# A change to a kernel

A Trainium2 kernel in raw Bass. Each change is traced through the code before it is run; then its result is given, and at the end why.

## The inputs

The reference program's inputs, by name, type and shape:

~~~text
x: float32 [8, 512, 512]
ctx_1024: float32 [8, 120, 512]
mask_Bx1xSxS2_ik1: int32 [8, 1, 512, 120]
L0_xattn_wq: float32 [512, 512]
L0_xattn_bq: float32 [512]
L0_xattn_wk: float32 [512, 512]
L0_xattn_bk: float32 [512]
L0_xattn_wv: float32 [512, 512]
L0_xattn_bv: float32 [512]
L0_xattn_wo: float32 [512, 512]
L0_xattn_bo: float32 [512]
L0_ffn_w1: float32 [2048, 512]
L0_ffn_b1: float32 [2048]
L0_ffn_w2: float32 [512, 2048]
L0_ffn_b2: float32 [512]
~~~

## The kernel

This version passes the check below. Parts that the changes do not touch are left out, as marked.

~~~python
from contextlib import ExitStack
import concourse.bass as bass
from concourse import mybir
ALU = mybir.AluOpType
ACT = mybir.ActivationFunctionType
F32 = mybir.dt.float32
F32R = mybir.dt.float32r
BF16 = mybir.dt.bfloat16
I32 = mybir.dt.int32
U8 = mybir.dt.uint8
AX_X = mybir.AxisListType.X
P = 128
# ... lines 13 to 20 left out
def xattn_bitffn_kernel(nc, x, ctx_in, mask, wq, bq, wk, bk, wv, bv, wo, bo, w1, b1, w2, b2, out):
    NB, S, D = x.shape
    S2 = ctx_in.shape[1]
    F = w1.shape[0]
    HD = 32
    HG = P // HD
    G = D // P
    T = S // P
    KD = D // P
    KF = F // P
    U = G * T
    CH = 512
    FC = F // CH
    GK = HG * S2
    SCALE = float(HD) ** -0.5
    assert S == CH and D == CH and GK <= CH and T == G and FC == 4 and KF == 16 and NB > 2
# ... lines 37 to 42 left out
    QR = 6
    TURNS, PROJ, MASK_AT, HIDE_AT, X_AT, CTX_AT, STATS_AT, LN1_AT = {}, {2: ("v", 0, 0)}, {}, {}, {}, {}, {}, {}
    for b in range(1, NB):
# ... lines 46 to 54 left out
        for u, (kind, k) in turns.items():
            TURNS[base + u] = (kind, b, k)
        for u, (kind, g) in proj.items():
            PROJ[base + u] = (kind, b, g)
# ... lines 59 to 80 left out
    YT = [("c", 0, 0), ("x", 0, 0), ("x", 0, 1), ("x", 0, 2), ("x", 0, 3), ("k", 0, 0)]
    FIRST = len(YT)
    AJ = [("k", 0, 0)] + [("q", 0, g) for g in range(G)]
    Y = [("x", 0, 0), ("k", 0, 0)]
    for n in range(NU):
# ... lines 86 to 95 left out
        if n in TURNS:
            YT.append(TURNS[n])
            Y.append(TURNS[n])
# ... lines 99 to 103 left out
    YT_N = {use: i for i, use in enumerate(YT)}
    AJ_N = {use: i for i, use in enumerate(AJ)}
    Y_N = {use: i for i, use in enumerate(Y)}
    YT_ACT = {use: i for i, use in enumerate(use for use in YT if use[0] != "k")}
    AJ_ACT = {use: i for i, use in enumerate(use for use in AJ if use[0] in ("q", "k", "o"))}
    with ExitStack() as stack:
        def sb(name, shape, dt=F32):
            return stack.enter_context(nc.sbuf_tensor(name, shape, dt))
        def psum(name, shape, dt=F32):
            return stack.enter_context(nc.psum_tensor(name, shape, dt))
        def sem(name):
            return stack.enter_context(nc.semaphore(name))
        ident = sb("ident", [P, P])
        neg_half = sb("neg_half", [P, T])
        masked_c = sb("masked_c", [P, 1])
        bq_col = sb("bq_col", [P, G])
        bk_col = sb("bk_col", [P, G])
        bv_row = sb("bv_row", [S2, D])
        bo_row = sb("bo_row", [P, D])
        b1_row = sb("b1_row", [P, F])
        b2_row = sb("b2_row", [P, D])
        wq_h = sb("wq_h", [P, KD, D], F32R)
# ... lines 126 to 132 stand in the diff
        w_abs = sb("w_abs", [P, 2, 4])
        w_mean = sb("w_mean", [P, 2])
        w_inv = sb("w_inv", [P, 2])
        w_deq = sb("w_deq", [P, 2])
        xn = sb("xn", [P, T, D])
        xnT_h = sb("xnT_h", [P, KD, S], F32R)
        xnT_l = sb("xnT_l", [P, KD, S], F32R)
        ctx_k = sb("ctx_k", [P, D])
# ... lines 141 to 154 stand in the diff
        bn1 = sb("bn1", [P, T, 6])
        mv1 = sb("mv1", [P, T, 2])
        ln1 = sb("ln1", [P, 3, T])
        x2 = sb("x2", [P, XR, D])
        yw = sb("yw", [P, 2, D])
        bn2 = sb("bn2", [P, T, 6])
        mv2 = sb("mv2", [P, T, 2])
        yq = sb("yq", [P, 6, T])
        y_deq = sb("y_deq", [P, 8])
        q_x = sb("q_x", [P, 2, D], BF16)
        q_xT = sb("q_xT", [P, 3, KD, P], BF16)
        hid = sb("hid", [P, 2, F])
        hs = sb("hs", [P, 7, T])
        h_deq = sb("h_deq", [P, T])
        q_h = sb("q_h", [P, F], BF16)
        q_hT = sb("q_hT", [P, 2, KF, P], BF16)
        ones = q_xT[:, 0, 0:2].rearrange("p k q -> p (k q)").bitcast(F32)
        mask0_in = yw[:].rearrange("p a d -> p (a d)").bitcast(I32)[:, 0:T * S2].rearrange("p (t c) -> p t c", t=T)
        stage = x2[:, 0:T].rearrange("p t d -> p (t d)")
        q_h_tail = xn[:, 0:2].rearrange("p t d -> p (t d)").bitcast(BF16)
        sq_tail = xn[:, 2:4].rearrange("p t d -> p (t d)").bitcast(BF16)
        ps_s = [psum(f"ps_s{i}", [P, CH]) for i in range(HG)]
        ps_t = psum("ps_t", [P, CH])
# ... lines 178 to 188 stand in the diff
        names += [f"piece{p}_in" for p in range(8)] + [f"first{t}_in" for t in range(T)]
        names += [f"res{i}_in" for i in range(XR)] + [f"out{i}" for i in range(XR)]
        names += [f"qxT{i}_in" for i in range(3)] + [f"qhT{i}_in" for i in range(2)]
        s = {n: sem(n) for n in names}
        def wait(eng, name, count):
            if count > 0:
                eng.wait_ge(s[name], count)
        x_v = x.rearrange("b (t p) d -> b p t d", p=P)
        xt_v = x.rearrange("b (t p) d -> b t p d", p=P)
        mask_v = mask.rearrange("b o (t p) k -> (b o) p t k", p=P)
        out_v = out.rearrange("b (t p) d -> b t p d", p=P)
        w1_v = w1.rearrange("(j c p) d -> j p c d", p=P, c=KF // 4)
# ... lines 201 to 206 stand in the diff
        Z0 = NU - UP0
        def y_bank(k):
            return ps_t if k >= NT - 4 and k % 2 == 0 else ps_y
        def rounded(k):
            return q_h_tail if k >= NT - 4 and k % 2 else q_h[:]
        def z_bank(j):
            return (ps_z, ps_s[0], ps_s[1])[(j - Z0) % 3] if j > Z0 else ps_z
        def turn_bank(use):
            i = YT_N[use]
            return (ps_t, ps_y, ps_z, ps_s[1], ps_s[2], ps_y)[i] if i < FIRST else ps_y
        def q_bank(a, g):
            return (ps_a, ps_s[3], ps_s[1], ps_s[2])[g] if a == 0 else ps_a
        def k_bank(a):
            return ps_t if a == 0 else ps_a
        def ready(p):
            if p in ROUND_DVE:
                return "w_ready_dve", ROUND_DVE.index(p) + 1
            return "w_ready_pool", ROUND_POOL.index(p) + 1
        block = stack.enter_context(nc.Block())
        @block.sync
        def _(sp):
            def load_piece(p):
                m, j = divmod(p, 4)
                if m == 0:
                    dst, src = piece_buf[p].rearrange("p (c d) -> p c d", d=D), w1_v[j]
                else:
                    dst, src = piece_buf[p], w2_v[j]
                sp.dma_start(dst, src).then_inc(s[f"piece{p}_in"], 16)
            def load_residual(k):
                b, t = divmod(k, T)
                if k == 2:
                    sp.wait_ge(s["wT_full"], 4 * (TURN.index(5) + 1))
                wait(sp, f"out{x2_at(k)}", 16 * (k // XR))
                sp.dma_start(x2[:, x2_at(k)], xt_v[b, t]).then_inc(s[f"res{x2_at(k)}_in"], 16)
            def turn_x(k):
                wait(sp, "qx_ready", k + 1)
                wait(sp, "z_full", FC * (k - 2))
                sp.dma_start_transpose(q_xT[:, k % 3], q_x[:, k % 2]).then_inc(s[f"qxT{k % 3}_in"], 16)
            def turn_h(k):
                if k == NT - 1:
                    sp.wait_ge(s["qh_last"], 1)
                else:
                    wait(sp, "qh_ready", k + 1)
                wait(sp, "y_full", k - 1)
                sp.dma_start_transpose(q_hT[:, k % 2], rounded(k)).then_inc(s[f"qhT{k % 2}_in"], 16)
            def store(k):
                b, t = divmod(k, T)
                wait(sp, "y_evac", k + 1)
                sp.dma_start(out_v[b, t], x2[:, x2_at(k)]).then_inc(s[f"out{x2_at(k)}"], 16)
            def slot(n):
                if n == 2:
                    sp.wait_ge(s["wT_full"], 4)
                    load_piece(6)
                if n == 3:
                    sp.wait_ge(s["wT_full"], 8)
                    load_piece(7)
                if n == 4:
                    sp.wait_ge(s["wo_split"], 1)
# ... lines 265 to 272 left out
                if k is not None:
                    load_residual(k)
                k = tile_at(n, QH0)
                if k is not None:
                    turn_h(k)
                if n in MASK_AT:
                    b = MASK_AT[n]
                    wait(sp, "turn_full", YT_N[("k", b, 0)] + 1)
                    sp.dma_start(mask_in, mask_v[b]).then_inc(s["mask_in"], 16)
                if n in X_AT:
                    b = X_AT[n]
                    wait(sp, "turn_full", YT_N[("x", b - 1, 3)] + 1)
                    sp.dma_start(xn[:], x_v[b]).then_inc(s["x_in"], 16)
                if n in CTX_AT:
                    b = CTX_AT[n]
                    wait(sp, "hidden_ready", b)
                    sp.dma_start(ctx_s, ctx_in[b]).then_inc(s["ctx_in"], 16)
            for t in range(T):
                sp.dma_start(xn[:, t], xt_v[0, t]).then_inc(s[f"first{t}_in"], 16)
# ... lines 292 to 298 stand in the diff
            sp.dma_start(wv_s[:], wv.rearrange("(k p) n -> p k n", p=P)).then_inc(s["wv_in"], 16)
            wait(sp, "turn_full", YT_N[("x", 0, 3)] + 1)
            sp.dma_start(xn[:], x_v[1]).then_inc(s["x_in"], 16)
            wait(sp, "turn_full", YT_N[("k", 0, 0)] + 1)
            sp.dma_start(ctx_s, ctx_in[1]).then_inc(s["ctx_in"], 16)
            sp.wait_ge(s["wq_split"], 1)
# ... lines 305 to 310 stand in the diff
                             ).then_inc(s["bias_in"], 16)
            for n in range(NU):
                slot(n)
            turn_x(29)
            store(26)
            turn_x(30)
            turn_h(28)
            turn_x(31)
            store(27)
            turn_h(29)
            turn_h(30)
            store(28)
            turn_h(31)
            for k in range(29, NT):
                store(k)
            for i in range(XR):
                wait(sp, f"out{i}", 16 * len(range((i - 4) % XR, NT, XR)))
        @block.tensor
        def _(pe):
            def wait_free(use):
                kind, a, k = use
                if kind == "x":
                    wait(pe, "xT_low", KD * a + k + 1)
# ... lines 334 to 340 stand in the diff
                    wait(pe, "y_evac", a + 1)
            def turn_free(use):
                if YT_N[use] >= FIRST or use[0] == "k":
                    wait_free(Y[Y_N[use] - 1])
                return turn_bank(use)
            def a_bank(use):
                i = AJ_N[use]
                if i >= 1:
                    kind, a, g = AJ[i - 1]
                    if kind == "w":
                        wait(pe, "x2_ready", a + 1)
                    elif kind == "o":
                        wait(pe, "oT_low", a + 1)
                    elif kind == "v":
                        wait(pe, "v_ready", a + 1)
                    else:
                        wait(pe, "a_evac", AJ_ACT[AJ[i - 1]] + 1)
                return ps_a
            def product3(bank, k, kinds):
                for i, (w, m) in enumerate(kinds):
                    last = nc.tensor.matmul(bank, w, m, start=(k == 0 and i == 0), stop=(k == KD - 1 and i == 2))
                return last
            def turn_xn(a, k):
                bank = turn_free(("x", a, k))
                wait(pe, "xn_ready", T * (a + 1))
                for t in range(T):
                    last = nc.tensor.transpose(bank[:, t * P:(t + 1) * P], xn[:, t, k * P:(k + 1) * P], ident[:])
                last.then_inc(s["turn_full"], 1)
            def turn_ctx(a):
                bank = turn_free(("c", a, 0))
                wait(pe, "ctx_in", 16 * (a + 1))
                for k in range(KD):
                    last = nc.tensor.transpose(bank[:, k * S2:(k + 1) * S2], ctx_s[:, k * P:(k + 1) * P],
                                               ident[0:S2, 0:S2])
                last.then_inc(s["turn_full"], 1)
            def turn_keys(a):
                bank = turn_free(("k", a, 0))
                wait(pe, "a_evac", AJ_ACT[("k", a, 0)] + 1)
                for g in range(G):
                    last = nc.tensor.transpose(bank[:, g * S2:(g + 1) * S2], ctx_s[:, g * P:(g + 1) * P],
                                               ident[0:S2, 0:S2])
# ... lines 382 to 390 stand in the diff
                if g == 0:
                    wait(pe, "xT_low", KD * (a + 1))
                for k in range(KD):
                    wh, wl = wq_h[:, k, g * P:(g + 1) * P], wq_l[:, k, g * P:(g + 1) * P]
                    last = product3(bank[:], k, ((wh, xnT_h[:, k]), (wh, xnT_l[:, k]), (wl, xnT_h[:, k])))
                last.then_inc(s["a_full"], 1)
            def scores(k):
                a = k // T
                wait(pe, "keyT_ready", a + 1)
                if k % T == 0:
                    wait(pe, "a_evac", AJ_ACT[("q", a, G - 1)] + 1)
                wait(pe, "exp_done", G * k)
                for g in range(G):
                    for i in range(HG):
                        rows = slice(i * HD, (i + 1) * HD)
                        last = nc.tensor.matmul(ps_s[i][:, g * S2:(g + 1) * S2], qT[rows, k % QR, g],
                                                keyT[rows, a % 2, g], start=True, stop=True)
                last.then_inc(s["sc_full"], 1)
            def turn_probs(n):
                if n == 0:
                    wait(pe, "a_evac", AJ_ACT[("k", 0, 0)] + 1)
                wait(pe, "p_evac", n)
                wait(pe, "prob_ready", n + 1)
                for g in range(G):
                    last = nc.tensor.transpose(ps_t[0:S2, g * P:(g + 1) * P], prob[:, n % 3, g * S2:(g + 1) * S2],
                                               ident[:])
                last.then_inc(s["p_full"], 1)
            def attend(k):
                a = k // T
                bank = a_bank(("o", k, 0))
                wait(pe, "v_ready", a + 1)
                wait(pe, "p_evac", G * k + HG)
                for g in range(G):
                    for i in range(HG):
                        h = g * HG + i
                        last = nc.tensor.matmul(bank[i * HD:(i + 1) * HD, g * P:(g + 1) * P],
                                                v_s[:, a % 2, h * HD:(h + 1) * HD], probT[0:S2, i, g],
                                                start=True, stop=True)
                last.then_inc(s["a_full"], 1)
            def project_out(k):
                bank = a_bank(("w", k, 0))
# ... lines 432 to 438 stand in the diff
                j = FC * k + c
                if j == 0:
                    pe.wait_ge(s["wT_act"], 16)
                    pe.wait_ge(s["wT_dve"], 8)
                if j <= Z0:
                    wait(pe, "z_evac", j)
                else:
                    wait(pe, "z_evac", j - 2)
                    if j <= Z0 + 2:
                        pe.wait_ge(s["exp_done"], NU)
                if c == 0:
                    wait(pe, f"qxT{k % 3}_in", 16 * (k // 3 + 1))
                bank = z_bank(j)
                for i in range(KD):
                    last = nc.tensor.matmul(bank[:], q_xT[:, k % 3, i], w1T[:, i, c * CH:(c + 1) * CH],
                                            start=(i == 0), stop=(i == KD - 1))
                last.then_inc(s["z_full"], 1)
            def ffn_down(k, half):
                if half == 0:
# ... lines 458 to 461 left out
                    else:
                        wait(pe, "p_evac", NU)
                        wait(pe, "y_evac", k - 1)
                    wait(pe, f"qhT{k % 2}_in", 16 * (k // 2 + 1))
                for f in range(8 * half, 8 * half + 8):
                    last = nc.tensor.matmul(y_bank(k)[:], q_hT[:, k % 2, f], w2T[:, f], start=(f == 0), stop=(f == KF - 1))
                if half == 1:
                    last.then_inc(s["y_full"], 1)
            def total_weights(m):
                pe.wait_ge(s["abs_act"], 2 * (m + 1))
                pe.wait_ge(s["abs_dve"], 2 * (m + 1))
                wait(pe, "xT_low", 2)
                wait(pe, "wT_act", 8 * m)
                nc.tensor.matmul(ps_z[:, 0:4], ones, w_abs[:, m], start=True, stop=True).then_inc(s["w_sum"], 1)
            def turn_piece(j, quarters):
                p = TURN[j]
                wait(pe, *ready(p))
                for q in quarters:
                    if q % 2 == 0:
                        wait(pe, "wT_act", 2 * j + q // 2)
                        bank = ps_z
                    else:
                        wait_free(Y[Y_N[("m", j, q)] - 1])
                        bank = ps_y
                    for c in range(4):
                        col = c * D + q * P if p < 4 else (4 * q + c) * P
                        last = nc.tensor.transpose(bank[:, c * P:(c + 1) * P], piece_buf[p][:, col:col + P], ident[:])
                    last.then_inc(s["wT_full"], 1)
            def slot(n):
                if n >= LAG:
                    turn_probs(n - LAG)
                k = tile_at(n, ATT0)
                if k is not None:
                    attend(k)
                if n == TOTAL_AT:
                    total_weights(1)
                if n in TURN_AT:
                    turn_piece(TURN_AT.index(n), (0, 1))
                if n >= UP0:
                    ffn_up((n - UP0) // FC, (n - UP0) % FC)
                if n % G == 0:
                    scores(n // G)
                if n in PROJ:
# ... lines 505 to 514 stand in the diff
                if n in TURN_AT:
                    turn_piece(TURN_AT.index(n), (2, 3))
                if n in TURNS:
                    kind, b, k = TURNS[n]
                    if kind == "x":
                        turn_xn(b, k)
                    elif kind == "c":
                        turn_ctx(b)
                    else:
                        turn_keys(b)
                for half in range(2):
                    k = tile_at(n, DOWN0 + half)
                    if k is not None:
                        ffn_down(k, half)
            def keep_busy(times):
                for _ in range(times):
                    nc.tensor.transpose(ps_s[0][:, 0:P], ident[:], ident[:])
            def first_q(w, m, i):
                for k in range(KD):
                    last = nc.tensor.matmul(ps_a[:], w[:, k, 0:P], m[:, k], start=(i == 0 and k == 0),
                                            stop=(i == 2 and k == KD - 1))
                return last
            pe.wait_ge(s["consts_pool"], 2)
            keep_busy(40)
            turn_ctx(0)
            keep_busy(12)
            for k in range(KD):
                turn_xn(0, k)
            pe.wait_ge(s["wq_high"], 1)
            wait(pe, "turn_evac", YT_ACT[("x", 0, 3)] + 1)
            first_q(wq_h, xnT_h, 0)
# ... lines 546 to 552 stand in the diff
            for g in range(1, G):
                project_q(0, g)
            total_weights(0)
            for n in range(NU):
                slot(n)
            turn_probs(NU - 3)
            ffn_up(28, 2)
            ffn_up(28, 3)
            project_out(30)
            turn_probs(NU - 2)
            ffn_up(29, 0)
            turn_probs(NU - 1)
            ffn_down(27, 0)
            attend(31)
            ffn_up(29, 1)
            project_out(31)
            ffn_up(29, 2)
            ffn_up(29, 3)
            ffn_down(27, 1)
            for c in range(FC):
                ffn_up(30, c)
            for c in range(FC):
                ffn_up(31, c)
            for k in range(28, NT):
                for half in range(2):
                    ffn_down(k, half)
        @block.scalar
        def _(act):
            def evac_turn(use):
                kind, a, k = use
                wait(act, "turn_full", YT_N[use] + 1)
                bank = turn_bank(use)
# ... lines 585 to 592 stand in the diff
                    wait(act, "a_full", AJ_N[("o", k - 1, 0)] + 1)
                wait(act, "p_full", n + 1)
                nc.scalar.copy(probT[0:S2, i], ps_t[0:S2, :].rearrange("p (g q) -> p g q", g=G)
                               ).then_inc(s["p_evac"], 1)
            def evac_q(a, g):
                wait(act, "a_full", AJ_N[("q", a, g)] + 1)
                first = T * a % QR
                whole = min(T, QR - first)
                last = nc.scalar.activation(qT[:, first:first + whole, g],
                                            q_bank(a, g)[:, 0:whole * P].rearrange("p (t q) -> p t q", q=P),
                                            ACT.Identity, bias=bq_col[:, g:g + 1], scale=SCALE)
                if whole < T:
                    last = nc.scalar.activation(qT[:, 0:T - whole, g],
                                                ps_a[:, whole * P:CH].rearrange("p (t q) -> p t q", q=P),
                                                ACT.Identity, bias=bq_col[:, g:g + 1], scale=SCALE)
# ... lines 608 to 614 stand in the diff
            def exps(n):
                wait(act, "sc_max", n + 1)
                wait(act, "p_full", n - 2)
                for g in range(G):
                    last = nc.scalar.activation(prob[:, n % 3, g * S2:(g + 1) * S2],
                                                ps_s[n % HG][:, g * S2:(g + 1) * S2], ACT.Exp,
                                                bias=nmax[:, n % 4, g:g + 1], accum_out=psums[:, n % 4, g:g + 1])
                last.then_inc(s["exp_done"], 1)
            def gelu(k):
                wait(act, "z_evac", FC * (k + 1))
                nc.scalar.activation(hid[:, k % 2], hid[:, k % 2], ACT.Gelu).then_inc(s["gelu_done"], 1)
            def square_h(k):
                wait(act, "gelu_done", k + 1)
                if k >= NT - 4:
                    wait(act, "sq_done", k)
                elif k > 0:
                    wait(act, f"qhT{(k - 1) % 2}_in", 16 * ((k - 1) // 2 + 1))
                nc.scalar.activation(sq_tail if k >= NT - 4 else q_h[:], hid[:, k % 2], ACT.Square, accum_out=hs[:, 0, k % T:k % T + 1]
                                     ).then_inc(s["sq_done"], 1)
# ... lines 634 to 648 left out
            def slot(n):
                if n - 1 in TURN_AT:
                    evac_piece(TURN_AT.index(n - 1), 2)
                if n - 1 in PROJ and PROJ[n - 1][0] == "k" and n % G != 3:
                    evac_keys(PROJ[n - 1][1])
                if n - 1 in PROJ and PROJ[n - 1][0] == "q" and n % G != 3:
                    evac_q(*PROJ[n - 1][1:])
                if n - 1 in TURNS and TURNS[n - 1][0] != "k":
                    evac_turn(TURNS[n - 1])
# ... lines 658 to 666 left out
                if n == 3:
                    act.wait_ge(s["wo_in"], 16)
                    nc.scalar.copy(wo_h[:], stage.rearrange("p (k n) -> p k n", k=KD)).then_inc(s["wo_high"], 1)
                if n in PROJ and PROJ[n][0] == "k" and n % G == 2:
                    evac_keys(PROJ[n][1])
                if n in PROJ and PROJ[n][0] == "q" and n % G == 2:
# ... lines 673 to 685 left out
            for k in range(KD):
# ... lines 687 to 693 left out
            evac_q(0, 2)
            evac_q(0, 3)
            for n in range(NU):
                slot(n)
            exps(NU - 1)
            evac_probs(NU - 3)
            evac_probs(NU - 2)
            gelu(28)
            evac_probs(NU - 1)
            evac_o(31)
            square_h(28)
            for k in range(29, NT):
                gelu(k)
                square_h(k)
        @block.vector
        def _(dve):
            v = nc.vector
            def xT_low(a, k):
# ... lines 712 to 721 stand in the diff
                wait(dve, "a_full", AJ_N[("v", a, 0)] + 1)
                v.tensor_tensor(v_s[:, a % 2], ps_a[0:S2, :], bv_row[:], ALU.add).then_inc(s["v_ready"], 1)
            def add_bk(a):
                wait(dve, "turn_full", YT_N[("k", a, 0)] + 1)
                v.tensor_tensor(keyT[:, a % 2],
                                turn_bank(("k", a, 0))[:, 0:G * S2].rearrange("p (g c) -> p g c", g=G),
                                bk_col[:].unsqueeze(2).to_broadcast([P, G, S2]), ALU.add
                                ).then_inc(s["keyT_ready"], 1)
            def ln1_stats(a, t):
                if a == 0:
                    dve.wait_ge(s[f"first{t}_in"], 16)
                else:
                    wait(dve, "x_in", 16 * a)
                v.bn_stats(out=bn1[:, t], in_=xn[:, t]).then_inc(s["ln1_part"], 1)
                wait(dve, "ln1_part", T * a + t + 1)
                v.bn_aggr(out=mv1[:, t], in_=bn1[:, t]).then_inc(s["ln1_stats"], 1)
            def hide(a, src):
                wait(dve, "mask_in", 16 * (a + 1))
                v.tensor_scalar(hidden_key[:, a % 2], src, 0.0, None, ALU.is_equal).then_inc(s["hidden_ready"], 1)
            def softmax_max(n):
                k, i = divmod(n, G)
                sc = ps_s[i][:, 0:GK].rearrange("p (g c) -> p g c", g=G)
# ... lines 744 to 746 left out
                v.copy_predicated(sc, hidden_key[:, k // T % 2, k % T].unsqueeze(1).to_broadcast([P, G, S2]),
                                  masked_c[:].unsqueeze(2).to_broadcast([P, G, S2])).then_inc(s["sc_masked"], 1)
# ... lines 749 to 754 left out
            def residual(k):
                wait(dve, "xres_ready", k + 1)
                wait(dve, "a_full", AJ_N[("w", k, 0)] + 1)
                v.tensor_tensor(x2[:, x2_at(k)], ps_a[:], x2[:, x2_at(k)], ALU.add).then_inc(s["x2_ready"], 1)
# ... lines 759 to 764 left out
            def ln2_scales(k):
# ... lines 766 to 768 left out
                v.tensor_scalar(yw[:, k % 2], x2[:, x2_at(k)], mv2[:, t, 0:1], None, ALU.subtract
# ... lines 770 to 811 left out
            def weight_scales(m):
# ... lines 813 to 816 left out
                v.tensor_scalar(w_mean[:, m:m + 1], w_mean[:, m:m + 1], 1.0 / (D * F), QUANT_FLOOR, ALU.mult, ALU.max
# ... lines 818 to 837 left out
            def evac_piece(j, q):
                m, r = divmod(TURN[j], 4)
                dve.wait_ge(s["wT_full"], 4 * j + q + 1)
                if m == 0:
                    dst, src = w1T[:, q, r * CH:(r + 1) * CH], ps_y[:]
                else:
                    dst = w2T[:, 4 * q:4 * q + 4, r * P:(r + 1) * P]
                    src = ps_y[:].rearrange("p (c d) -> p c d", c=4)
                v.tensor_scalar(dst, src, -MAGIC, None, ALU.add).then_inc(s["wT_dve"], 1)
            def slot(n):
                k = tile_at(n, RES0)
                if k is not None:
                    residual(k)
                if n > 1:
                    invert_sums(n - 2)
                k = tile_at(n, LOW0)
                if k is not None and (n in PROJ or n not in TURNS):
                    oT_low(k)
                k = tile_at(n, YOUT0)
                if k is not None:
                    evac_down(k)
                k = tile_at(n, LOW0)
                if k is not None and n not in PROJ and n in TURNS:
                    oT_low(k)
                if n - 1 in TURN_AT:
                    evac_piece(TURN_AT.index(n - 1), 3)
                if n - 1 in PROJ and PROJ[n - 1][0] == "v":
                    add_bv(PROJ[n - 1][1])
                if n - 1 in TURNS and TURNS[n - 1][0] == "k":
# ... lines 867 to 872 stand in the diff
                    weight_scales(1)
                if n >= UP0:
                    evac_up((n - UP0) // FC, (n - UP0) % FC)
                if n in TURN_AT:
                    evac_piece(TURN_AT.index(n), 1)
                if n % G == 0:
                    softmax_max(n)
                if n in ROUND_DVE_AT:
                    round_piece(ROUND_DVE_AT[n])
                if n == 3:
                    dve.wait_ge(s["wo_high"], 1)
                    v.tensor_tensor(wo_l[:], stage.rearrange("p (k n) -> p k n", k=KD), wo_h[:].bitcast(F32),
                                    ALU.subtract).then_inc(s["wo_split"], 1)
                if n in SUM_DVE_AT:
                    sum_abs(SUM_DVE_AT[n])
                k = tile_at(n, ABS0)
                if k is not None:
                    h_scale(k)
                k = tile_at(n, LN20)
# ... lines 892 to 896 left out
                if n in HIDE_AT:
                    hide(HIDE_AT[n], mask_in)
                if n in STATS_AT:
                    b, tiles = STATS_AT[n]
                    for t in tiles:
                        ln1_stats(b, t)
            v.memset(masked_c[:], MASKED_SCORE).then_inc(s["consts_dve"], 1)
            for t in range(T):
                ln1_stats(0, t)
            for half in range(2):
                dve.wait_ge(s["ln1_math"], 3 * half + 3)
                for t in (2 * half, 2 * half + 1):
                    v.tensor_scalar(xn[:, t], xn[:, t], ln1[:, 2, t:t + 1], ln1[:, 1, t:t + 1], ALU.add, ALU.mult
                                    ).then_inc(s["xn_ready"], 1)
            dve.wait_ge(s["bias_col_in"], 32)
            v.tensor_scalar(bq_col[:], bq_col[:], SCALE, None, ALU.mult).then_inc(s["bias_ready"], 1)
            for k in range(KD):
                xT_low(0, k)
            dve.wait_ge(s["wq_high"], 1)
# ... lines 916 to 921 stand in the diff
            weight_scales(0)
            for n in range(NU):
                if n == UP0:
                    dve.wait_ge(s["bias_in"], 48)
                slot(n)
            evac_down(26)
            oT_low(30)
            invert_sums(NU - 2)
            evac_up(28, 2)
            evac_up(28, 3)
            invert_sums(NU - 1)
            residual(30)
            evac_up(29, 0)
            ln2_stats(30)
            ln2_scales(30)
            oT_low(31)
            evac_up(29, 1)
            h_scale(28)
# ... lines 940 to 959 left out
        def _(pool):
            gp = nc.gpsimd
            def ln1_factors(a, lo, hi, done):
                wait(pool, "ln1_stats", T * a + hi)
                gp.tensor_scalar(ln1[:, 0, lo:hi], mv1[:, lo:hi, 1], LN_EPS, 1.0, ALU.add, ALU.mult
                                 ).then_inc(s["ln1_math"], 1)
                wait(pool, "ln1_math", done + 1)
                gp.tensor_tensor(ln1[:, 1, lo:hi], ln1[:, 0, lo:hi], neg_half[:, lo:hi], ALU.pow
                                 ).then_inc(s["ln1_math"], 1)
                gp.tensor_scalar(ln1[:, 2, lo:hi], mv1[:, lo:hi, 0], -1.0, 0.0, ALU.mult, ALU.add
                                 ).then_inc(s["ln1_math"], 1)
                wait(pool, "ln1_math", done + 3)
            def ln1_apply(tiles):
                for t in tiles:
                    gp.tensor_scalar(xn[:, t], xn[:, t], ln1[:, 2, t:t + 1], ln1[:, 1, t:t + 1], ALU.add, ALU.mult
                                     ).then_inc(s["xn_ready"], 1)
            def add_bo(k):
                wait(pool, f"res{x2_at(k)}_in", 16 * (k // XR + 1))
                gp.tensor_tensor(x2[:, x2_at(k)], x2[:, x2_at(k)], bo_row[:], ALU.add).then_inc(s["xres_ready"], 1)
            def round_x(k):
                t = k % T
                wait(pool, "y_scales", 2 * k + 2)
                gp.tensor_scalar(yw[:, k % 2], yw[:, k % 2], yq[:, 2, t:t + 1], MAGIC, ALU.mult, ALU.add
# ... lines 983 to 986 left out
                gp.tensor_scalar(q_x[:, k % 2], yw[:, k % 2], 1.0, -MAGIC, ALU.mult, ALU.add
                                 ).then_inc(s["qx_ready"], 1)
            def y_factor(k):
                t = k % T
                wait(pool, "ln2_stats", k + 1)
                gp.tensor_scalar(yq[:, 3, t:t + 1], mv2[:, t, 1:2], 1.0 + RMS_EPS, RMS_EPS * LN_EPS, ALU.mult, ALU.add
                                 ).then_inc(s["y_math"], 1)
                wait(pool, "y_math", 3 * k + 1)
                gp.tensor_tensor(yq[:, 4, t:t + 1], yq[:, 3, t:t + 1], neg_half[:, 0:1], ALU.pow
                                 ).then_inc(s["y_math"], 1)
                wait(pool, "y_math", 3 * k + 2)
                gp.tensor_tensor(yq[:, 5, t:t + 1], yq[:, 4, t:t + 1], yq[:, 0, t:t + 1], ALU.mult
                                 ).then_inc(s["y_math"], 1)
                wait(pool, "y_math", 3 * k + 3)
                gp.tensor_scalar(y_deq[:, k % 8:k % 8 + 1], yq[:, 5, t:t + 1], QUANT_FLOOR, w_deq[:, 0:1], ALU.max,
                                 ALU.mult).then_inc(s["ydeq_ready"], 1)
            def add_b2(k):
                wait(pool, "y_sub", k + 1)
                gp.tensor_tensor(x2[:, x2_at(k)], x2[:, x2_at(k)], b2_row[:], ALU.add).then_inc(s["x2b2_ready"], 1)
            def normalize(n):
                wait(pool, "inv_ready", n + 1)
                pr = prob[:, n % 3].rearrange("p (h c) -> p h c", h=HG)
                gp.tensor_tensor(pr, pr, pinv[:, n % 4].unsqueeze(2).to_broadcast([P, HG, S2]), ALU.mult
                                 ).then_inc(s["prob_ready"], 1)
            def round_h(k):
# ... lines 1012 to 1014 left out
                gp.tensor_scalar(hid[:, k % 2], hid[:, k % 2], hs[:, 5, t:t + 1], MAGIC, ALU.mult, ALU.add
# ... lines 1016 to 1021 left out
                gp.tensor_scalar(rounded(k), hid[:, k % 2], 1.0, -MAGIC, ALU.mult, ALU.add).then_inc(s["qh_ready"], 1)
            def h_factor(k):
# ... lines 1024 to 1027 left out
                gp.tensor_scalar(hs[:, 1, t:t + 1], hs[:, 0, t:t + 1], 1.0 / F, RMS_EPS, ALU.mult, ALU.add
                                 ).then_inc(s["h_rms"], 1)
                wait(pool, "h_rms", 3 * k + 1)
                gp.tensor_tensor(hs[:, 2, t:t + 1], hs[:, 1, t:t + 1], neg_half[:, 0:1], ALU.pow
                                 ).then_inc(s["h_rms"], 1)
                wait(pool, "h_rms", 3 * k + 2)
                gp.tensor_tensor(hs[:, 6, t:t + 1], hs[:, 3, t:t + 1], hs[:, 2, t:t + 1], ALU.mult
                                 ).then_inc(s["h_rms"], 1)
                wait(pool, "h_rms", 3 * k + 3)
                gp.tensor_scalar(h_deq[:, t:t + 1], hs[:, 6, t:t + 1], QUANT_FLOOR, w_deq[:, 1:2], ALU.max, ALU.mult
                                 ).then_inc(s["hdeq_ready"], 1)
            def round_piece(p):
# ... lines 1040 to 1043 left out
                gp.tensor_scalar(piece, piece, w_inv[:, m:m + 1], MAGIC, ALU.mult, ALU.add
                                 ).then_inc(s["w_round_pool"], 1)
                pool.wait_ge(s["w_round_pool"], i + 1)
                gp.tensor_scalar(piece, piece, MAGIC + 1.0, MAGIC - 1.0, ALU.min, ALU.max
                                 ).then_inc(s["w_ready_pool"], 1)
            def slot(n):
# ... lines 1050 to 1064 left out
                if k is not None:
                    add_b2(k)
                k = tile_at(n, BO0)
                if k is not None:
                    if k == 0:
                        pool.wait_ge(s["bias_in"], 48)
                    add_bo(k)
                for b, half in LN1_AT.get(n, ()):
                    if half == 0:
                        ln1_factors(b, 0, T, 3 * b + 3)
                    ln1_apply((2 * half, 2 * half + 1))
            gp.memset(ident[:], 0.0).then_inc(s["consts_pool"], 1)
            pool.wait_ge(s["consts_pool"], 1)
            gp.affine_select(out=ident[:], in_=ident[:], compare_op=ALU.not_equal, fill=1.0, base=0,
                             pattern=[[-1, P]], channel_multiplier=1).then_inc(s["consts_pool"], 1)
            gp.memset(neg_half[:], -0.5).then_inc(s["consts_pool"], 1)
            gp.memset(ones, 1.0).then_inc(s["consts_pool"], 1)
            pool.wait_ge(s["consts_pool"], 4)
            for half in range(2):
# ... lines 1084 to 1089 stand in the diff
            normalize(NU - 2)
            round_x(29)
            normalize(NU - 1)
            y_factor(29)
            h_factor(27)
            add_bo(31)
            add_b2(29)
            round_x(30)
            y_factor(30)
            round_h(28)
            round_x(31)
            y_factor(31)
            h_factor(28)
            round_h(29)
            round_h(30)
            add_b2(30)
            add_b2(31)
            for k in range(29, NT):
                h_factor(k)
# ... lines 1109 to 1111 left out
def kernel(**inputs):
# ... lines 1113 to 1118 left out
    for name in _INS:
        a = _np.ascontiguousarray(inputs[name])
        arrays[f"in_{name}_dram"] = a
        args.append(nc.dram_tensor(f"in_{name}_dram", a.shape, _mybir.dt.from_np(a.dtype), kind="ExternalInput").ap())
    for i, (shape, dtype) in enumerate(_OUTS):
        dt = _mybir.dt.from_np(_np.dtype(dtype))
        args.append(nc.dram_tensor(f"out_{i}_dram", shape, dt, kind="ExternalOutput").ap())
# ... lines 1126 to 1128 left out
~~~

## The check

Each version is built for the chip and then run in the instruction-level simulator with its race detector on. The run must end, and the outputs must be finite and agree with the reference within bounds. A version can fail by a data race, a semaphore race, a deadlock, NaN or inf, wrong values, a read of memory that it has not written, or a refusal by the build. The simulator fills memory that was never written with NaN and refuses most reads of bytes that still belong to an earlier tile.

## Change 1, to the kernel above

~~~diff
--- before.py
+++ after.py
@@ -126,7 +126,8 @@
         wq_l = sb("wq_l", [P, KD, D], F32R)
         wo_h = sb("wo_h", [P, KD, D], F32R)
         wo_l = sb("wo_l", [P, KD, D], F32R)
-        wk_s = sb("wk_s", [P, KD, D])
+        wk_h = sb("wk_h", [P, KD, D], F32R)
+        wk_l = sb("wk_l", [P, KD, D], F32R)
         wv_s = sb("wv_s", [P, KD, D])
         w1T = sb("w1T", [P, KD, F], BF16)
         w2T = sb("w2T", [P, KF, D], BF16)
@@ -141,14 +142,16 @@
         ctx_s = ctx_k[0:S2]
         mask_in = ctx_k[:].bitcast(I32)[:, 0:T * S2].rearrange("p (t c) -> p t c", t=T)
         ctxT = sb("ctxT", [P, KD, S2])
+        ctxT_h = sb("ctxT_h", [P, KD, S2], F32R)
+        ctxT_l = sb("ctxT_l", [P, KD, S2], F32R)
         keyT = sb("keyT", [P, 2, G, S2])
         v_s = sb("v_s", [S2, 2, D])
         hidden_key = sb("hidden_key", [P, 2, T, S2], U8)
         qT = sb("qT", [P, QR, G, P])
         prob = sb("prob", [P, 3, GK])
         probT = sb("probT", [P, HG, G, P])
-        oT_h = sb("oT_h", [P, 2, G, P], F32R)
-        oT_l = sb("oT_l", [P, 2, G, P], F32R)
+        oT_h = sb("oT_h", [P, G, P], F32R)
+        oT_l = sb("oT_l", [P, G, P], F32R)
         nmax = sb("nmax", [P, 4, HG])
         psums = sb("psums", [P, 4, HG])
         pinv = sb("pinv", [P, 4, HG])
@@ -178,11 +181,11 @@
         ps_a = psum("ps_a", [P, CH])
         ps_z = psum("ps_z", [P, CH])
         ps_y = psum("ps_y", [P, CH])
-        names = """wq_in wk_in wv_in wo_in wq_high wq_split wo_high wo_split bias_in bv_in
+        names = """wq_in wk_in wv_in wo_in wq_high wq_split wk_high wk_split wo_high wo_split bias_in bv_in
             bias_col_in x_in ctx_in mask_in consts_pool consts_dve bias_ready
             abs_act abs_dve w_sum w_stats w_round_dve w_round_pool w_ready_dve w_ready_pool wT_full wT_act wT_dve
             ln1_part ln1_stats ln1_math xn_ready hidden_ready
-            p_full p_evac turn_full turn_evac xT_low keyT_ready a_full a_evac v_ready oT_low
+            p_full p_evac turn_full turn_evac xT_low keyT_ready ctx_plain ctx_low a_full a_evac v_ready oT_low
             sc_full sc_masked sc_max exp_done inv_ready prob_ready
             xres_ready x2_ready ln2_part ln2_stats y_sub y_abs y_scales y_magic qx_ready y_math ydeq_ready x2b2_ready
             z_full z_evac gelu_done sq_done h_abs h_scales h_magic qh_ready h_rms hdeq_ready y_full y_evac last_magic qh_last""".split()
@@ -201,6 +204,7 @@
         w2_v = w2.rearrange("(j p) f -> j p f", p=P)
         raw2 = [w2T[:, 8 * i:8 * i + 8].rearrange("p k d -> p (k d)").bitcast(F32) for i in range(2)]
         raw_h = q_hT[:].rearrange("p a k q -> p (a k q)").bitcast(F32)
+        wk_raw = raw_h.rearrange("p (k n) -> p k n", k=KD)
         piece_buf = (hid[:, 0], hid[:, 1], raw2[0], raw2[1], raw_h, stage, hid[:, 0], hid[:, 1])
         def x2_at(k):
             return (k + 4) % XR
@@ -292,7 +296,7 @@
             sp.dma_start(ctx_s, ctx_in[0]).then_inc(s["ctx_in"], 16)
             sp.dma_start(stage.rearrange("p (k n) -> p k n", k=KD), wq.rearrange("(k p) n -> p k n", p=P)
                          ).then_inc(s["wq_in"], 16)
-            sp.dma_start(wk_s[:], wk.rearrange("(k p) n -> p k n", p=P)).then_inc(s["wk_in"], 16)
+            sp.dma_start(wk_raw, wk.rearrange("(k p) n -> p k n", p=P)).then_inc(s["wk_in"], 16)
             sp.dma_start(mask0_in, mask_v[0]).then_inc(s["mask_in"], 16)
             for p in range(4):
                 load_piece(p)
@@ -305,6 +309,8 @@
             sp.dma_start(stage.rearrange("p (k n) -> p k n", k=KD), wo.rearrange("(k p) n -> p k n", p=P)
                          ).then_inc(s["wo_in"], 16)
             sp.dma_start(bv_row[:], bv.rearrange("(a d) -> a d", a=1).to_broadcast([S2, D])).then_inc(s["bv_in"], 16)
+            sp.wait_ge(s["wk_split"], 1)
+            wait(sp, "a_full", AJ_N[("k", 0, 0)] + 1)
             load_piece(4)
             for v, dst in ((bo, bo_row), (b1, b1_row), (b2, b2_row)):
                 sp.dma_start(dst[:], v.rearrange("(a d) -> a d", a=1).to_broadcast([P, v.shape[0]])
@@ -334,7 +340,8 @@
                 elif kind == "k":
                     wait(pe, "keyT_ready", a + 1)
                 elif kind == "c":
-                    wait(pe, "turn_evac", YT_ACT[use] + 1)
+                    wait(pe, "ctx_plain", a)
+                    wait(pe, "ctx_low", a)
                 elif kind == "m":
                     wait(pe, "wT_dve", 2 * a + k // 2 + 1)
                 else:
@@ -382,9 +389,19 @@
                 last.then_inc(s["turn_full"], 1)
             def project_ctx(a, what, w):
                 bank = k_bank(a) if what == "k" and a == 0 else a_bank((what, a, 0))
-                wait(pe, "turn_evac", YT_ACT[("c", a, 0)] + 1)
+                if a == 0:
+                    wait(pe, "turn_evac", YT_ACT[("c", 0, 0)] + 1)
+                else:
+                    wait(pe, "ctx_plain", a)
                 for k in range(KD):
                     last = nc.tensor.matmul(bank[0:S2, :], ctxT[:, k], w[:, k], start=(k == 0), stop=(k == KD - 1))
+                last.then_inc(s["a_full"], 1)
+            def project_keys(a):
+                bank = a_bank(("k", a, 0))
+                wait(pe, "ctx_low", a)
+                for k in range(KD):
+                    ch, cl = ctxT_h[:, k], ctxT_l[:, k]
+                    last = product3(bank[0:S2, :], k, ((ch, wk_h[:, k]), (ch, wk_l[:, k]), (cl, wk_h[:, k])))
                 last.then_inc(s["a_full"], 1)
             def project_q(a, g):
                 bank = q_bank(a, g) if a == 0 else a_bank(("q", a, g))
@@ -432,7 +449,7 @@
                 if k == 0:
                     pe.wait_ge(s["wo_split"], 1)
                 for g in range(KD):
-                    oh, ol = oT_h[:, k % 2, g], oT_l[:, k % 2, g]
+                    oh, ol = oT_h[:, g], oT_l[:, g]
                     last = product3(bank[:], g, ((oh, wo_h[:, g]), (oh, wo_l[:, g]), (ol, wo_h[:, g])))
                 last.then_inc(s["a_full"], 1)
             def ffn_up(k, c):
@@ -505,10 +522,12 @@
                     kind, b, g = PROJ[n]
                     if kind == "q":
                         project_q(b, g)
+                    elif kind == "k":
+                        project_keys(b)
                     else:
-                        if kind == "v" and b == 0:
+                        if b == 0:
                             pe.wait_ge(s["wv_in"], 16)
-                        project_ctx(b, kind, wk_s if kind == "k" else wv_s)
+                        project_ctx(b, "v", wv_s)
                 k = tile_at(n, WO0)
                 if k is not None:
                     project_out(k)
@@ -546,7 +565,7 @@
             pe.wait_ge(s["xT_low"], KD)
             first_q(wq_h, xnT_l, 1)
             pe.wait_ge(s["wk_in"], 16)
-            project_ctx(0, "k", wk_s)
+            project_ctx(0, "k", wk_raw)
             pe.wait_ge(s["wq_split"], 1)
             first_q(wq_l, xnT_h, 2).then_inc(s["a_full"], 1)
             turn_keys(0)
@@ -585,8 +604,12 @@
                 if kind == "x":
                     nc.scalar.copy(xnT_h[:, k], bank[:]).then_inc(s["turn_evac"], 1)
                 else:
-                    nc.scalar.copy(ctxT[:], bank[:, 0:KD * S2].rearrange("p (k c) -> p k c", k=KD)
-                                   ).then_inc(s["turn_evac"], 1)
+                    rows = bank[:, 0:KD * S2].rearrange("p (k c) -> p k c", k=KD)
+                    if a == 0:
+                        nc.scalar.copy(ctxT[:], rows).then_inc(s["turn_evac"], 1)
+                    else:
+                        nc.scalar.copy(ctxT_h[:], rows).then_inc(s["turn_evac"], 1)
+                        nc.scalar.copy(ctxT[:], rows).then_inc(s["ctx_plain"], 1)
             def evac_probs(n):
                 k, i = divmod(n, G)
                 if i == 0 and k > 0:
@@ -608,7 +631,7 @@
                 last.then_inc(s["a_evac"], 1)
             def evac_o(k):
                 wait(act, "a_full", AJ_N[("o", k, 0)] + 1)
-                nc.scalar.copy(oT_h[:, k % 2], ps_a[:].rearrange("p (g q) -> p g q", g=G)).then_inc(s["a_evac"], 1)
+                nc.scalar.copy(oT_h[:], ps_a[:].rearrange("p (g q) -> p g q", g=G)).then_inc(s["a_evac"], 1)
             def evac_keys(a):
                 wait(act, "a_full", AJ_N[("k", a, 0)] + 1)
                 nc.scalar.copy(ctx_s, k_bank(a)[0:S2, :]).then_inc(s["a_evac"], 1)
@@ -712,10 +735,14 @@
                 wait(dve, "turn_evac", YT_ACT[("x", a, k)] + 1)
                 v.tensor_tensor(xnT_l[:, k], turn_bank(("x", a, k))[:], xnT_h[:, k].bitcast(F32), ALU.subtract
                                 ).then_inc(s["xT_low"], 1)
+            def ctx_low(a):
+                wait(dve, "turn_evac", YT_ACT[("c", a, 0)] + 1)
+                v.tensor_tensor(ctxT_l[:], ps_y[:, 0:KD * S2].rearrange("p (k c) -> p k c", k=KD),
+                                ctxT_h[:].bitcast(F32), ALU.subtract).then_inc(s["ctx_low"], 1)
             def oT_low(k):
                 wait(dve, "a_evac", AJ_ACT[("o", k, 0)] + 1)
-                v.tensor_tensor(oT_l[:, k % 2], ps_a[:].rearrange("p (g q) -> p g q", g=G),
-                                oT_h[:, k % 2].bitcast(F32), ALU.subtract).then_inc(s["oT_low"], 1)
+                v.tensor_tensor(oT_l[:], ps_a[:].rearrange("p (g q) -> p g q", g=G),
+                                oT_h[:].bitcast(F32), ALU.subtract).then_inc(s["oT_low"], 1)
             def add_bv(a):
                 if a == 0:
                     dve.wait_ge(s["bv_in"], 16)
@@ -867,6 +894,8 @@
                     add_bk(TURNS[n - 1][1])
                 if n % G:
                     softmax_max(n)
+                if n - 1 in TURNS and TURNS[n - 1][0] == "c":
+                    ctx_low(TURNS[n - 1][1])
                 if n - 1 in TURNS and TURNS[n - 1][0] == "x":
                     xT_low(*TURNS[n - 1][1:])
                 if n == SCALES_AT:
@@ -916,6 +945,8 @@
             v.tensor_tensor(wq_l[:], stage.rearrange("p (k n) -> p k n", k=KD), wq_h[:].bitcast(F32), ALU.subtract
                             ).then_inc(s["wq_split"], 1)
             hide(0, mask0_in)
+            dve.wait_ge(s["wk_high"], 1)
+            v.tensor_tensor(wk_l[:], wk_raw, wk_h[:].bitcast(F32), ALU.subtract).then_inc(s["wk_split"], 1)
             sum_abs(1)
             add_bk(0)
             sum_abs(3)
@@ -1084,6 +1115,8 @@
                 ln1_factors(0, 2 * half, 2 * half + 2, 3 * half)
             pool.wait_ge(s["wq_in"], 16)
             gp.tensor_copy(wq_h[:], stage.rearrange("p (k n) -> p k n", k=KD)).then_inc(s["wq_high"], 1)
+            pool.wait_ge(s["wk_in"], 16)
+            gp.tensor_copy(wk_h[:], wk_raw).then_inc(s["wk_high"], 1)
             round_piece(0)
             for n in range(NU):
                 slot(n)
~~~

### Trace

1. The hunks, in order.
- `wk_s` is replaced by `wk_h`, `wk_l` (F32R, [P, 4, 512]).
- New `ctxT_h`, `ctxT_l` (F32R, [P, 4, S2]); `oT_h`, `oT_l` lose their two-slot axis.
- New semaphores `wk_high`, `wk_split`, `ctx_plain`, `ctx_low`.
- `wk_raw` is an F32 view of `q_hT`, the same bytes as `piece_buf[4]`.
- SP loads `wk` into `wk_raw`.
- SP waits on `wk_split` and `a_full` before `load_piece(4)`.
- PE `wait_free` for kind "c" waits on `ctx_plain` and `ctx_low` at `a`.
- `project_ctx` waits on `ctx_plain` for a > 0; new `project_keys` with `product3`.
- `project_out` reads single-slot `oT_h`, `oT_l`.
- PE slot sends kind "k" to `project_keys`.
- Prologue `project_ctx(0, "k", wk_raw)`.
- ACT `evac_turn` for "c", a > 0: two copies out of the bank.
- ACT `evac_o` writes single-slot `oT_h`.
- DVE: new `ctx_low(a)` reading `ps_y`; `oT_low` single-slot.
- DVE slot calls `ctx_low` one slot after a "c" turn.
- DVE prologue forms `wk_l`; Pool prologue forms `wk_h`.

2. Space and shapes. D = 512, KD = 4. `wk_s` was 4·512·4 = 8192 bytes a partition; the pair is 16384, so +8192. `oT_h` and `oT_l` each fall from 2·4·128·4 = 4096 to 2048, so −4096. `GK = 4·S2 <= 512` gives S2 ≤ 128; the two `ctxT` halves add 32·S2 bytes, at most 4096. Growth is 4 to 8 KiB. XR and the budget are not printed, so the total cannot be formed. `q_hT` is 2·16·128·2 = 8192 bytes = 2048 F32, which `k=KD` splits into [4, 512], the shape of `wk`.

3. Operands. Pool's `gp.tensor_copy(wk_h[:], wk_raw)` is SBUF to SBUF. `ctx_low` takes one PSUM input and one SBUF input, within the one-PSUM-input limit of VectorE. The DMA into `wk_raw` is F32 to F32, no cast, so SP may issue it. `project_keys` pairs F32R with F32R, output [S2, 512] in one bank, `start` only at k = 0, i = 0.

4. Is `wk_raw` overwritten by `load_piece(4)` before its readers finish? There are three readers. Pool's copy increments `wk_high`. DVE does `dve.wait_ge(s["wk_high"], 1)`, reads `wk_raw`, increments `wk_split`. PE's `project_ctx(0, "k", wk_raw)` is the first increment of `a_full`, and `AJ_N[("k", 0, 0)] + 1` = 1. SP waits on `wk_split` ≥ 1 and `a_full` ≥ 1 before the load, which covers all three. Each reader is behind `wk_in` ≥ 16: Pool and PE directly, DVE through `wk_high`.

5. Do the new prologue waits form a cycle? Pool's copy needs only `wk_in`, issued early on SP. DVE's subtraction needs only `wk_high`. SP's new waits come after the `wk` load, and PE's key projection needs `wk_in` and `turn_evac` ≥ 1, neither behind `load_piece(4)`. No cycle in the printed lines. The first `project_keys(1)` reads `wk_h`, `wk_l` after `ctx_low` ≥ 1, which DVE issues after the `wk_split` instruction with waited work in between; the order is carried.

6. Counts of the new semaphores. `ctx_plain` and `ctx_low` are incremented once per batch a ≥ 1, so both equal `a` after batch `a`: 1 at a = 1, 7 at a = 7 (NT = 32 tiles, T = 4). `Y` begins with ("x",0,0), ("k",0,0), so kind "c" reaches `wait_free` only with a ≥ 1. `turn_evac` still gets one increment per "c" use, so `YT_ACT` stays right. PE does not rewrite `ps_y` before both readers are done.

7. Single-slot `oT_h`, `oT_l`: can `evac_o(k+1)` overwrite what `project_out(k)` reads? `evac_o(k+1)` waits for `a_full` of ("o", k+1). `attend` and `project_out` share `ps_a` on PE. The tail runs `project_out(30)`, `attend(31)`, `project_out(31)`, so `project_out(k)` precedes `attend(k+1)`. The Trainium skill, "TensorE: Matmul & The Clock Gate", states that matmuls start and end in program order, so the `a_full` of `attend(31)` implies `project_out(30)` is complete. `oT_low(k+1)` follows `a_evac` of that copy. `oT_low(k)` reading `oT_h` is finished earlier still, as the next user of `ps_a` waits on `oT_low` ≥ k+1. ATT0 and WO0 are left out, so mid-loop order is seen only through the tail; with the same spacing it closes.

8. `ps_y` during a "c" turn, a = 1. `turn_bank` gives `ps_y` for every index ≥ FIRST = 6. PE's `turn_ctx(1)` writes `ps_y[:, 0:KD*S2]` and increments `turn_full`. ACT then issues:
`nc.scalar.copy(ctxT_h[:], rows).then_inc(s["turn_evac"], 1)`
`nc.scalar.copy(ctxT[:], rows).then_inc(s["ctx_plain"], 1)`
DVE issues:
`wait(dve, "turn_evac", YT_ACT[("c", a, 0)] + 1)`
then reads `ps_y[:, 0:KD * S2]`, all 128 partitions.
Is DVE's read ordered against ACT's second copy? `turn_evac` fires when the first copy completes. The second copy reads the same bank directly after it. `ctx_low` does not wait on `ctx_plain`; the only waits on `ctx_plain` are on PE. ACT's second copy does not wait on `ctx_low` either.

9. Is there an indirect order? In DVE's slot n (turn at n−1), `ctx_low` stands behind `softmax_max(n)` when `n % G` is nonzero. Its waits are left out, and the TURNS slots are left out too. What the printed lines give: `softmax_max(n)` reads `ps_s[n % 4]`, filled by `scores(n // 4)` at the first slot of the group, which on PE is not after the turn of slot n−1 unless n is a multiple of 4, and then `softmax_max` comes after `ctx_low`. Earlier DVE items of slot n (`residual`, `oT_low`, `evac_down`, `invert_sums(n - 2)`) depend on ACT work such as `evac_o` or `exps(n-2)`. `exps(n-2)` precedes slot n's `evac_turn`. `oT_low(k)` at slot n would carry the order only if `evac_o(k)` stands after `evac_turn` in the same ACT slot; the offsets are not printed. No printed line ties the two reads.

10. Consequence. The Trainium skill, "PSUM — Partial Sum Buffer", states that two engines on one bank and quadrant at the same time raise a collision error, a ScalarE read against a VectorE read included, and that colliding reads return wrong data. Here both read the same columns of `ps_y` on all four quadrants with nothing between them. For the "x" turns and for `oT_low`, ACT makes one read and DVE waits for it; the "c" turn now has a second ACT read past the increment that DVE waits on. It recurs for a = 1 to 7.

11. `ctxT`, `ctxT_h`, `ctxT_l` reuse: ACT's copies for a+1 wait on `turn_full` of `turn_ctx(a+1)`, issued on PE after the key and value projections of batch a. `ctxT_l` is first read after `ctx_low` ≥ 1 wrote it, so no unwritten bytes are read. The three-term product drops only low×low, a small error.

12. Weighing. The alias of `wk_raw`, the counts and the single-slot `oT` close on printed waits. A refusal for SBUF space is possible, given 4 to 8 KiB of growth against an unknown total, and would come first, but no printed figure shows it. The unordered pair of reads of `ps_y`, ACT's `ctxT` copy against DVE's `ctx_low`, stands in the printed code and is met at the first "c" turn, batch 1. An indirect order through left-out lines could close it. The forecast is a PSUM bank conflict reported as a data race.

Verdict before the run: it fails with a data race (chance of passing: 30 in 100).

### Result

The version failed with a data race.

~~~text
PsumBankConflict: PSUM bank conflict (core 0): DVE READ(ps_y) and the earlier Activation READ(ps_y) both use PSUM bank 7, partitions 0-31, and nothing orders them: the earlier instruction is Activation instruction #27 and engine DVE is only synchronized with Activation instructions through #26.
Prior Instruction I-5224 : ACT TensorCopy out=[dt.float32@ctxT_set:[[480, 128], [1, 480]]] in=[dt.float32@ps_y_set:[[512, 128], [1, 480]]]  update:S[ctx_plain]++1
Current Instruction I-6783 : DVE TensorTensor wait:S[turn_evac]>=6 out=[dt.float32r@ctxT_l_set:[[480, 128], [1, 480]]] in=[dt.float32@ps_y_set:[[512, 128], [1, 480]], dt.float32@ctxT_h_set:[[480, 128], [1, 480]]] op=AluOpType.subtract  update:S[ctx_low]++1
~~~

## Trying a fix

Steps 8 to 10 found this fault. Activation instruction #27 is the `ctxT` copy; DVE's `turn_evac` >= 6 (batch 1) covers only #26, the `ctxT_h` copy. `ctx_low` must also wait for `ctx_plain` >= a, in the one function serving all batches.

~~~diff
--- before.py
+++ after.py
@@ -738,4 +738,5 @@
             def ctx_low(a):
                 wait(dve, "turn_evac", YT_ACT[("c", a, 0)] + 1)
+                wait(dve, "ctx_plain", a)
                 v.tensor_tensor(ctxT_l[:], ps_y[:, 0:KD * S2].rearrange("p (k c) -> p k c", k=KD),
                                 ctxT_h[:].bitcast(F32), ALU.subtract).then_inc(s["ctx_low"], 1)
~~~

`ctx_plain` reaches a when ACT's second copy of batch a ends, so DVE reads `ps_y` after both ACT reads. That copy follows the first directly and waits for nothing, so no cycle arises. The next increment needs a later context turn, behind `ctx_low`. No space is added. What remains is a hidden fault, such as the single-slot `oT_h` resting on left-out offsets; passing is likely. Chance of passing: 88 in 100.

The patched version passed the check.

The run confirms the added wait in the simulator; the patched version was not run on a chip. It cures the fault: ACT's `ctxT` copy and DVE's `ctx_low` can no longer read `ps_y` at once. "`ctx_low` must also wait" is too strong: swapping ACT's two copies, each keeping its increment, would order them too, though that was not run. "all batches" is wrong: `ctx_low` serves "c" turns with a > 0. `oT_h` offsets stay unprinted.

## Why change 1 failed

The deciding rule is in the Trainium skill, "PSUM — Partial Sum Buffer": two engines may not use one bank and quadrant at once, reads against reads included. Before the change DVE did not read the "c" turn, and for "x" turns `xT_low` waits on the only ScalarE read of that turn. By that page a chip raises `PSUM_COLLISION` and can return wrong data if the reads overlap.

The trace in hindsight. Step 8 decided it, by seeing that only PE waits on `ctx_plain`. Step 9 rested on left-out lines; the message settles that no indirect order reaches the second copy at a = 1.

Step 2's open question of space is settled: the build accepted the kernel, so it fits, though the total stays unprinted. The 480 columns give S2 = 120, so growth is 8192 − 4096 + 3840 = 7936 bytes.

Step 5's "needs only" is too strong in both places. Pool's `wk_h` copy also stands behind the `wq_in` wait, and DVE's subtraction behind `hide(0, mask0_in)`, which waits on `mask_in`. SP issues both loads before its new waits, so the absence of a cycle there holds.

Step 4 (the `wk_raw` alias), step 7 (single-slot `oT_h` and `oT_l`, resting on unprinted offsets) and step 6's "7", taken from tail constants, stand unchanged in the patched version, which passed the simulator.

To carry over. When a change adds an access to a PSUM bank and quadrant that another engine also uses, check that an order, in either direction and direct or indirect, covers the new access too. A wait on the increment of an earlier access does not cover a later one. Two reads from different engines on one bank and quadrant need an order even though neither writes.
